# A change to a kernel

A Trainium2 kernel in raw Bass. Each change is traced through the code before it is run; then its result is given, and at the end why.

## The inputs

From the reference program:

~~~python
kernel_name = 'mk_vit_tower_d1_tok_img768_r4_41cbb2'
~~~

The reference program's inputs, by name, type and shape:

~~~text
x: float32 [64, 3, 224, 224]
L0_tok_W: float32 [192, 768]
L0_tok_b: float32 [192]
L0_tok_class_token: float32 [1, 192]
L0_tok_pos_embed: float32 [197, 192]
L0_attn_w_qkv: float32 [192, 576]
L0_attn_w_proj: float32 [192, 192]
L0_attn_b_proj: float32 [192]
L0_ffn_gumbel_weights: float32 [3]
L0_ffn_n1l_g: float32 [192]
L0_ffn_n1l_b: float32 [192]
L0_ffn_n1s_g: float32 [192]
L0_ffn_n1s_b: float32 [192]
L0_ffn_w_qkv: float32 [192, 576]
L0_ffn_w_proj: float32 [192, 192]
L0_ffn_b_proj: float32 [192]
L0_ffn_n2l_g: float32 [192]
L0_ffn_n2l_b: float32 [192]
L0_ffn_n2s_g: float32 [192]
L0_ffn_n2s_b: float32 [192]
L0_ffn_w_fc1: float32 [192, 768]
L0_ffn_b_fc1: float32 [768]
L0_ffn_w_fc2: float32 [768, 192]
L0_ffn_b_fc2: float32 [192]
~~~

## The kernel

This version passes the check below. Parts that the changes do not touch are left out, as marked.

~~~python
import concourse.bass as bass
from concourse import mybir
from contextlib import ExitStack
import numpy as np
B, NTOK, D = 64, 197, 192
HEADS, HD = 12, 16
HID = 4 * D
NP, PS, CH, IMG = 14, 16, 3, 224
T = 99
TI = 2 * T
TP = 2 * TI
PAIRS = B // 2
LARGE = PAIRS // 2
HC = HID // 128
NPASS = 5
KEEP_CH = [D, D // 2, D // 3]
KEEP_HEADS = [HEADS, HEADS // 2, HEADS // 3]
IMW = 2 * PS + IMG * NP
EPS = 1e-5
HT_SLOTS = 9
def attention(x):
    steps = []
    for k in range(12):
        steps.append((x, "score", k))
        if k >= 2 and k % 2 == 0:
            steps.append((x, "pv", k // 2 - 1))
# ... lines 27 to 36 stand in the diff
    out, j = [], 0
    for i, s in enumerate(a):
        out.append(s)
        while j < len(b) and (j + 1) * len(a) <= (i + 1) * len(b):
            out.append(b[j])
            j += 1
    return out + b[j:]
def mlp(branches):
    steps = []
    for n in range(branches):
# ... lines 47 to 70 stand in the diff
    x, what, n = step
    if what == "tok":
        return {"tok_made": 1, f"bank_read{turn}": 1}
    if what in ("xT", "v", "back", "proj", "mrow", "fc1", "fc2"):
# ... lines 75 to 86 left out
    if what in SCORE_STEPS:
# ... lines 88 to 90 left out
    if what == "norm":
        s = {"stats_ready": 2, "var_ready": 1, "rstd_ready": 1, "xn_ready": 1}
# ... lines 93 to 117 stand in the diff
            if what == "ot":
                self.turn[step] = self.turn[(x, "pv", 2 * n)]
# ... lines 120 to 131 left out
        self.per = so_far
        self.end = {k: self.start.get(k, 0) + self.count * so_far.get(k, 0) for k in {**start, **so_far}}
    def value(self, name, inside, it):
        base = self.start.get(name, 0) + inside
        per = self.per.get(name, 0)
        if self.count == 1 or per == 0:
            return base
        return (it - self.first) * per + base
# ... lines 140 to 145 stand in the diff
def make_phases():
    phases, start = [], dict(LEAD)
# ... lines 148 to 157 left out
def build(nc, I, out):
# ... lines 159 to 161 left out
    with ExitStack() as ctx:
        def sb(name, shape, dt=f32):
            return ctx.enter_context(nc.sbuf_tensor(name, shape, dt))
# ... lines 165 to 167 left out
        pos = sb("pos", [T, 2, D])
        w_tok = sb("w_tok", [2 * CH * PS, PS // 2, D])
        w_in = {x: sb(f"w_in_{x}", [128, NPASS, 3 * D], f32r) for x in "ab"}
        w_out = {x: sb(f"w_out_{x}", [128, NPASS, D], f32r) for x in "ab"}
# ... lines 172 to 175 left out
        const_out = {x: sb(f"const_out_{x}", [T, D]) for x in "ab"}
        const_fc2 = sb("const_fc2", [T, D])
# ... lines 178 to 186 stand in the diff
        fc1_raw = sb("fc1_raw", [128, HC])
        img = sb("img", [2 * CH * PS, IMW])
        xn = {x: sb(f"xn_{x}", [T, 4, D]) for x in "ab"}
        parts = {x: sb(f"parts_{x}", [128, 4 * 2 * D]) for x in "ab"}
        xT = {x: sb(f"xT_{x}", [128, 3, TP], f32r) for x in "ab"}
        qk_hi = {x: sb(f"qk_hi_{x}", [128, 3, TP]) for x in "ab"}
        q_st = {x: sb(f"q_st_{x}", [128, 6, TP], f32r) for x in "ab"}
        k_st = {x: sb(f"k_st_{x}", [128, 6, TP], f32r) for x in "ab"}
        vt = {x: sb(f"vt_{x}", [T, 4, HEADS, 32]) for x in "ab"}
# ... lines 196 to 201 stand in the diff
        stats = {x: sb(f"stats_{x}", [T, 4, 6]) for x in "ab"}
        mv = {x: sb(f"mv_{x}", [T, 4, 2]) for x in "ab"}
        ve = {x: sb(f"ve_{x}", [T, 2, 4]) for x in "ab"}
        rstd = {x: sb(f"rstd_{x}", [T, 2, 4]) for x in "ab"}
        rden = {x: sb(f"rden_{x}", [T, 4, HEADS]) for x in "ab"}
        carrier = sb("carrier", [1, 1 + len(LEAD)])
        neg_max = sb("neg_max", [T, 4, HEADS])
        max_rows = sb("max_rows", [HEADS, TP], f32r)
        xs = {x: parts[x][0:T, :].rearrange("p (t n) -> p t n", t=4) for x in "ab"}
# ... lines 211 to 216 stand in the diff
        names = sorted({n for p in phases for n in p.end})
        sem = {n: ctx.enter_context(nc.semaphore(n)) for n in names}
# ... lines 219 to 221 left out
        setup_done = ctx.enter_context(nc.semaphore("setup_done"))
        setup_link = ctx.enter_context(nc.semaphore("setup_link"))
        def slots(n):
            return stage[:, 0:3 * n].rearrange("p (s n) -> p s n", s=3)
        def raw(n, s):
# ... lines 227 to 236 stand in the diff
                        (rden["a"][0:2, 0, 0:6], I["tok_rows"][:, D:TI])] + [
                            (k_st["b"][64 * e + 48:64 * e + 49, t, :].bitcast(f32), one_row) for e in range(2) for t in range(6)]
            if task == "in_a":
                return [(slots(3 * D), I["w_in_a"])]
            if task == "in_b":
                return [(slots(3 * D), I["w_in_b"]), (gain[:, :], I[f"n1{set_}_g"]), (shift[:, :], I[f"n1{set_}_b"])]
            if task == "out_a":
# ... lines 244 to 260 stand in the diff
                at_load[k, task], at_task[k, task] = n_load, n_task
        def setup_sync(sp, k):
            for task in TASKS[k]:
                if at_task[k, task] > 1:
                    sp.wait_ge(setup_done, at_task[k, task] - 1)
                for dst, src in loads(k, task):
                    sp.dma_start(dst, src).then_inc(setup_in, 16)
        def setup_tensor(pe, k):
            mm = nc.tensor.matmul
            for task in TASKS[k]:
# ... lines 271 to 278 left out
                if task == "in_b":
                    for c in range(3):
                        mm(bank[:, 1, c:c + 1], raw(576, 0)[:, c * 128:(c + 1) * 128], shift[:, 0:1], start=True, stop=False)
                        mm(bank[:, 1, c:c + 1], raw_hi(576)[:, c * 128:(c + 1) * 128], shift[64:128, 1:2], start=False, stop=True)
                    for c, n in ((0, 128), (1, 64)):
# ... lines 284 to 290 stand in the diff
                if task in ("const_a", "const_b"):
                    last = mm(bank[0:T, 3, 0:D], ones[0:1, 0:T], bout_row[:, :], start=True, stop=task == "const_a")
# ... lines 293 to 295 left out
                if task == "fc1":
                    for n in range(phases[k].branches):
                        low = min(KEEP_CH[n], 128)
                        for m in range(HC):
                            at = bank[:, (0, 2, 3)[n], m:m + 1]
                            last = mm(at, stage[0:low, m * 128:(m + 1) * 128], shift[0:low, 0:1], start=True, stop=low < 128)
                            if low == 128:
# ... lines 303 to 309 stand in the diff
        def vbr(c):
# ... lines 311 to 319 stand in the diff
            def link(ins):
                links[0] += 1
                ins.then_inc(setup_link, 1)
# ... lines 323 to 326 left out
                return nc.vector.tensor_tensor(w[64:128, 4, :], raw_hi(n), w[64:128, 1, :].bitcast(f32), ALU.subtract)
            for task in TASKS[k]:
# ... lines 329 to 337 stand in the diff
                                                   pos[:, :, :], ALU.add)
                if task in ("in_a", "in_b"):
# ... lines 340 to 348 left out
                        link(nc.vector.tensor_scalar(q, q, HD ** -0.5, None, ALU.mult))
                    last = store(w_in[task[-1]], 3 * D)
# ... lines 351 to 357 stand in the diff
                        link(nc.vector.tensor_tensor(b2_row[:, :], bank[0:1, 0, 0:D], b2_row[:, :], ALU.mult))
                    link(nc.vector.memset(stage[:, 3 * D:3 * D + 2 * T], 1.0))
# ... lines 360 to 364 left out
                if task == "fc1":
                    for n in range(phases[k].branches):
                        nc.vector.tensor_tensor(bias_fc1[:, n, :], bank[:, (0, 2, 3)[n], 0:HC], fc1_raw[:, :], ALU.add)
                    for s in range(3):
                        link(nc.vector.tensor_scalar(raw(HID, s), raw(HID, s), gain[:, s:s + 1], None, ALU.mult))
# ... lines 370 to 376 stand in the diff
                        at = 0
                        for n in range(3):
# ... lines 379 to 381 left out
                    last = nc.vector.tensor_copy(const_fc2[:, :], bank[0:T, 1, 0:D])
                last.then_inc(setup_done, 1)
        def tok_rows(v):
            nc.vector.tensor_copy(w_fc2[0:2, 0, 0:D - T], rows[0:2, D + T:2 * D])
# ... lines 386 to 396 stand in the diff
                        n += 3 + 1
                    if task == "in_b":
                        n += 3 + 3 + 1
                    if task == "out_a":
                        n += 1
                    if task == "out_b":
# ... lines 403 to 409 stand in the diff
            return nc.tensor.matmul(dst, lhs, rhs, start=first, stop=last)
        def by_feature(dst, x, w, col, width, n0=0, n=TP):
# ... lines 412 to 420 left out
        def unit(n):
            g, i, hp = n // 4, (n // 2) % 2, n % 2
            return g, i, hp, 2 * g + hp
# ... lines 424 to 430 stand in the diff
                for g in range(2):
                    for c in range(CH):
                        p = (g * CH + c) * PS
                        at = PS - g * (PS // 2)
                        sp.dma_start(img[p:p + PS, at:at + NP * IMG].rearrange("p (py w) -> p py w", w=IMG),
                                     I["x"][b, c].rearrange("(py ph) w -> ph py w", ph=PS)).then_inc(sem["img_in"], 16)
# ... lines 437 to 441 left out
                    sp.wait_ge(sem["pv_done"], v)
# ... lines 443 to 457 left out
        def tensor_step(pe, ph, step, it):
# ... lines 459 to 464 left out
            if what == "tok":
                bank_free()
                pe.wait_ge(sem["img_in"], ph.upto("img_in", ("a", "img", n), it))
                for u in range(2):
                    for j in range(PS // 2):
                        at = u * (T - 1) * PS + u * PS + j
                        ins = tile_mm(bank[0:T, t, u * D:(u + 1) * D], img[:, at:at + (T - 1) * PS + 1:PS],
                                      w_tok[:, j, :], j == 0, j == PS // 2 - 1)
                ins.then_inc(sem["tok_made"], 1)
# ... lines 474 to 480 stand in the diff
                ins.then_inc(sem[f"bank_full{t}"], 1)
# ... lines 482 to 490 stand in the diff
                    ins = by_feature(bank[:, t, 0:TP], x, w_fc1, n % HC * 128, KEEP_CH[n // HC])
# ... lines 492 to 495 left out
                ins.then_inc(sem[f"bank_full{t}"], 1)
            if what in SCORE_STEPS:
# ... lines 498 to 500 left out
                pe.wait_ge(sem[f"stack_in_{x}"], ph.upto(f"stack_in_{x}", (x, "stack", 0), it))
# ... lines 502 to 512 left out
                ins.then_inc(sem[f"score_full{t}"], 1)
            if what == "pv":
# ... lines 515 to 525 stand in the diff
                        for e in range(2):
# ... lines 527 to 556 stand in the diff
                    for m in range(HC):
                        ins = tile_mm(bank[0:T, t, u * D:u * D + width], hid[:, (br * HC + m) % HT_SLOTS, tt * T:(tt + 1) * T],
                                      w_fc2[:, m, at:at + width], m == 0, m == HC - 1)
                ins.then_inc(sem[f"bank_full{t}"], 1)
        def full(eng, ph, step, it):
            t = ph.turn[step]
            eng.wait_ge(sem[f"bank_full{t}"], ph.upto(f"bank_full{t}", step, it))
# ... lines 564 to 571 stand in the diff
            if what == "xT" and n % 3 != 1:
                t = full(act, ph, step, it)
                nc.scalar.activation(xT[x][:, n % 3, :], bank[:, t, 0:TP], ACT.Identity).then_inc(sem[f"bank_read{t}"], 1)
# ... lines 575 to 579 left out
            if what == "v":
                t = full(act, ph, step, it)
                nc.scalar.activation(vt[x][:, 2 * n:2 * n + 2, :, 0:HD],
                                     bank[0:T, t, 0:2 * D].rearrange("p (u h d) -> p u h d", u=2, h=HEADS),
                                     ACT.Identity).then_inc(sem[f"bank_read{t}"], 1)
# ... lines 585 to 595 stand in the diff
                nc.scalar.activation(max_rows[:, :], bank[0:HEADS, t, 0:TP], ACT.Identity).then_inc(sem[f"bank_read{t}"], 1)
            if what == "fc1":
                t = full(act, ph, step, it)
# ... lines 599 to 605 stand in the diff
                for i in range(2):
                    st = ("b", "fc2", 2 * ph.branches - 2 + i)
                    act.wait_ge(sem[f"bank_read{ph.turn[st]}"], ph.upto(f"bank_read{ph.turn[st]}", st, it))
# ... lines 609 to 611 left out
                            .then_inc(sem["out_done"], 16)
        def wait_xn(eng, ph, step, it):
            x, _, n = step
            if n == 1:
                st = (x, "back", 3)
                t = ph.turn[st]
                eng.wait_ge(sem[f"bank_read{t}"], ph.upto(f"bank_read{t}", st, it))
            else:
                eng.wait_ge(sem["xn_ready"], ph.upto("xn_ready", (x, "norm", n // 2), it))
        def pool_step(pool, ph, step, it):
            x, what, n = step
            if what == "norm":
# ... lines 624 to 669 stand in the diff
                v.wait_ge(sem["stats_ready"], ph.upto("stats_ready", step, it, 1))
                nc.vector.memset(carrier[:, 0:1], 0.0)
                for tt in range(4):
                    ins = nc.vector.bn_aggr(mv[x][:, tt, :], stats[x][:, tt, :])
                ins.then_inc(sem["stats_ready"], 1)
                v.wait_ge(sem["stats_ready"], ph.upto("stats_ready", step, it, 2))
                var = mv[x][:, :, 1]
                nc.vector.tensor_scalar(ve[x][:, 0, :], var, EPS, None, ALU.add)
# ... lines 678 to 692 stand in the diff
            if what == "qk":
                t = ph.turn[step]
                v.wait_ge(sem["qk_hi_ready"], ph.upto("qk_hi_ready", step, it))
                bias = bias_qk[:, n:n + 1] if x == "b" else 0.0
                nc.vector.scalar_tensor_tensor(qk_lo[x][:, n, :].bitcast(f32r), bank[:, t, 0:TP], bias, qk_hi[x][:, n, :],
                                               ALU.add, ALU.subtract).then_inc(sem[f"bank_read{t}"], 1)
# ... lines 699 to 705 left out
            if what == "ot":
                t = ph.turn[step]
                v.wait_ge(sem["pv_done"], ph.upto("pv_done", (x, "pv", 2 * n + 1), it))
# ... lines 709 to 712 left out
                else:
                    ins = nc.vector.tensor_copy(oT[x][:, n, :], bank[:, t, 0:TP])
# ... lines 715 to 720 stand in the diff
                nc.vector.tensor_tensor(xn[x][:, n, :].rearrange("p (h d) -> p h d", h=HEADS), o[:, :, 0:HD],
                                        rden[x][:, n, :].unsqueeze(2).to_broadcast([T, HEADS, HD]), ALU.mult)\
                    .then_inc(sem[f"bank_read{t}"], 1)
# ... lines 724 to 736 stand in the diff
                    dst, src = x2, y
                nc.vector.tensor_tensor(dst[:, 2 * n:2 * n + 2, :], bank[0:T, t, 0:2 * D].rearrange("p (u n) -> p u n", u=2),
                                        src[:, 2 * n:2 * n + 2, :], ALU.add).then_inc(sem[f"bank_read{t}"], 1)
# ... lines 740 to 756 stand in the diff
                    for step in ph.steps:
# ... lines 758 to 763 left out
        for k, ph in enumerate(phases):
            with nc.Block() as block:
# ... lines 766 to 772 left out
                def _(pool):
                    if k == 0:
                        nc.gpsimd.memset(neg_half[:, :], -0.5).then_inc(init, 1)
                        nc.gpsimd.memset(vt["a"][:, :, :, :], 1.0).then_inc(init, 1)
                        nc.gpsimd.memset(vt["b"][:, :, :, :], 1.0).then_inc(init, 1)
# ... lines 778 to 783 stand in the diff
                    if k == 0:
                        nc.vector.memset(ones[:, :], 1.0).then_inc(init, 1)
                        for at, (name, lead) in enumerate(LEAD.items()):
                            nc.vector.memset(carrier[:, 1 + at:2 + at], 0.0).then_inc(sem[name], lead)
# ... lines 788 to 797 left out
                        act.wait_ge(sem["out_done"], ph.end["out_done"])
# ... lines 799 to 809 left out
    def get(name):
        return np.asarray(inputs[name])
# ... lines 812 to 818 left out
    pos = np.zeros((TI, D), f)
# ... lines 820 to 853 left out
~~~

## The check

Each version is built for the chip and then run in the instruction-level simulator with its race detector on. The run must end, and the outputs must be finite and agree with the reference within bounds. A version can fail by a data race, a semaphore race, a deadlock, NaN or inf, wrong values, a read of memory that it has not written, or a refusal by the build. The simulator fills memory that was never written with NaN and refuses most reads of bytes that still belong to an earlier tile.

## Change 1, to the kernel above

~~~diff
--- before.py
+++ after.py
@@ -27,10 +27,10 @@
             if (k // 2 - 1) % 2 == 1:
                 steps.append((x, "ot", (k // 2 - 1) // 2))
     return steps + [(x, "pv", 5), (x, "ot", 2)]
-def split(x, n):
-    return [(x, "split", n)] + [(x, "xT", 3 * n + c) for c in range(3)]
+def transposes(x, n):
+    return [(x, "xT", 3 * n + c) for c in range(3)]
 def project_in(x):
-    return [(x, "qk", 0), (x, "qk", 1), (x, "qk", 2), (x, "stack", 0), (x, "v", 0), (x, "v", 1)]
+    return transposes(x, 0) + [(x, "qk", c) for c in range(3)] + [(x, "stack", 0), (x, "v", 0), (x, "v", 1)]
 def back(x):
     return [(x, "back", t) for t in range(4)]
 def merge(a, b):
@@ -47,24 +47,37 @@
         steps += [("b", "fc1", n * HC + m) for m in range(HC)]
         steps += [("b", "fc2", 2 * n), ("b", "fc2", 2 * n + 1)]
     return steps
-A_HEAD = [("a", "img", 0), ("a", "tok", 0), ("a", "img", 1)]
-A_IN = [("a", "tok", 1), ("a", "norm", 0)]
-A_OUT = [("a", "proj", 0), ("a", "proj", 1)]
-B_IN = [("b", "norm", 0)] + split("b", 0) + project_in("b")
-B_MAX = [("b", "max", k) for k in range(12)] + [("b", "mrow", 0)]
-B_OUT = [("b", "proj", 0), ("b", "proj", 1), ("b", "norm", 1)]
+def body(branches):
+    att_a, att_b, maxes, fc = attention("a"), attention("b"), [("b", "max", k) for k in range(12)], mlp(branches)
+    def at(att, kind, k):
+        return [s[1:] for s in att].index((kind, k)) + 1
+    a8, b3, b7 = at(att_a, "score", 7), at(att_b, "score", 2), at(att_b, "score", 6)
+    return ([("b", "const", 0)] + project_in("b") + project_in("a") + [("a", "img", 0)]
+            + maxes[:4] + merge(maxes[4:], att_a[:a8]) + [("b", "mrow", 0)] + att_a[a8:]
+            + [("a", "tok", 0), ("a", "img", 1)] + back("a")
+            + att_b[:b3] + [("a", "split", 1)] + att_b[b3:]
+            + back("b") + [("b", "split", 1), ("a", "tok", 1)]
+            + transposes("b", 1) + [("b", "proj", 0), ("b", "proj", 1), ("b", "norm", 1)]
+            + transposes("a", 1) + [("a", "proj", 0), ("a", "proj", 1)]
+            + [("b", "split", 2), ("b", "sum", 0)] + transposes("b", 2) + fc[:2]
+            + [("b", "norm", 0)] + fc[2:4] + [("b", "split", 0)] + fc[4:6]
+            + [("a", "norm", 0), ("a", "split", 0)] + fc[6:] + [("b", "out", 0)])
+A_HEAD = [("a", "img", 0), ("a", "tok", 0), ("a", "img", 1), ("a", "tok", 1), ("a", "norm", 0), ("a", "split", 0)]
+B_NEXT = [("b", "norm", 0), ("b", "split", 0)]
 def order(kind, branches):
-    att_a, att_b = attention("a"), attention("b")
-    tail = split("b", 2) + mlp(branches) + [("b", "out", 0)]
+    if kind == "first":
+        return A_HEAD
+    steps = body(branches)
     if kind == "a":
-        return A_HEAD + A_IN + split("a", 0) + project_in("a") + att_a + back("a") + split("a", 1) + A_OUT
+        return [s for s in steps if s[0] == "a" or s in B_NEXT]
     if kind == "b":
-        return B_IN + B_MAX + att_b + back("b") + split("b", 1) + B_OUT + tail
-    cut = [att_b.index(("b", "ot", g)) + 1 for g in (0, 1)]
-    return (A_HEAD + B_IN + A_IN + split("a", 0) + project_in("a") + B_MAX + att_a
-            + att_b[:cut[0]] + back("a") + att_b[cut[0]:cut[1]] + split("a", 1) + att_b[cut[1]:]
-            + back("b") + split("b", 1) + B_OUT + A_OUT + tail)
-PHASES = [("a", 0, 1, -1), ("ab", 1, LARGE, 0), ("ab", 3, PAIRS - LARGE - 1, LARGE), ("b", 3, 1, PAIRS - 1)]
+        return [s for s in steps if s[0] == "b" and s not in B_NEXT]
+    if kind == "last":
+        return [s for s in steps if s not in A_HEAD]
+    return steps
+PHASES = [("first", 0, 1, -2), ("a", 0, 1, -1), ("ab", 1, LARGE, 0), ("ab", 3, PAIRS - LARGE - 2, LARGE),
+          ("last", 3, 1, PAIRS - 2), ("b", 3, 1, PAIRS - 1)]
+LARGE_PHASE, SMALL = 2, 3
 BANK_STEPS = ("tok", "xT", "qk", "v", "pv", "back", "proj", "mrow", "fc1", "fc2")
 SCORE_STEPS = ("score", "max")
 def signals(step, turn):
@@ -93,25 +106,29 @@
         if (x, n) == ("a", 0):
             s["hb_ready"] = 1
         if (x, n) == ("b", 0):
-            s.update(y_ready=1, yb_ready=1)
-        if (x, n) == ("b", 1):
-            s.update(f_half=1, f_ready=1)
+            s.update(y_ready=1, hc_ready=1)
         return s
     if what == "split":
-        return {"hi_ready": 1, "split_done": 3}
+        return {"hi_ready": 1, f"split_done_{x}": 3}
+    if what == "sum":
+        return {"f_half": 1, "f_ready": 1}
+    if what == "const":
+        return {"yb_ready": 1}
     if what == "stack":
         return {f"stack_in_{x}": 24 * 16}
     if what == "out":
         return {"out_done": 4 * 16}
     raise KeyError(what)
-LEAD = {"out_done": 1, "f_ready": 1}
+LEAD = {"out_done": 1}
 class Phase:
     def __init__(self, spec, start):
         self.kind, self.branches, self.count, self.first = spec
         self.steps = order(self.kind, self.branches)
         self.start = dict(start)
         self.turn, self.before, self.after = {}, {}, {}
-        banks = scores = probs = 0
+        self.pos = {step: i for i, step in enumerate(self.steps)}
+        self.weights = [step for step in self.steps if step[1] == "score"]
+        banks = scores = 0
         so_far = {}
         for step in self.steps:
             x, what, n = step
@@ -140,6 +157,14 @@
     def upto(self, name, step, it, k=None):
         inside = self.after[step].get(name, 0) if k is None else self.before[step].get(name, 0) + k
         return self.value(name, inside, it)
+    def seen(self, name, by, step, it, k=None):
+        if by in self.pos and self.pos[by] < self.pos[step]:
+            return self.upto(name, by, it, k)
+        if self.count == 1:
+            return self.start.get(name) or None
+        inside = self.after[by].get(name, 0) if k is None else self.before[by].get(name, 0) + k
+        assert self.start[name] + inside > self.per[name]
+        return self.value(name, inside - self.per[name], it)
     def ahead(self, name, step, it):
         v = self.value(name, self.before[step].get(name, 0), it)
         return None if isinstance(v, int) and v == 0 else v
@@ -178,9 +203,6 @@
         gain = sb("gain", [128, 3])
         shift = sb("shift", [128, 3])
         v_bias = sb("v_bias", [128, 2])
-        rows = sb("rows", [3, 2 * D])
-        bout_row = sb("bout_row", [1, D])
-        b2_row = sb("b2_row", [1, D])
         gum_row = sb("gum_row", [1, 3])
         gum_col = sb("gum_col", [3, 1])
         gum_all = sb("gum_all", [128, 3])
@@ -196,6 +218,7 @@
         probs = sb("probs", [T, 4, 2, TP])
         h = sb("h", [T, 4, D])
         h2 = sb("h2", [T, 4, D])
+        h2c = sb("h2c", [T, 4, D])
         y = sb("y", [T, 4, D])
         x2 = sb("x2", [T, 4, D])
         hid = sb("hid", [128, HT_SLOTS, TP])
@@ -211,6 +234,9 @@
         qk_lo = {x: parts[x][:, 0:3 * TP].rearrange("p (c n) -> p c n", c=3) for x in "ab"}
         oT = qk_hi
         stage = hid[:, :, :].rearrange("p s n -> p (s n)")
+        rows = hid[0:3, 7, 0:2 * D]
+        bout_row = hid[0:1, 6, 0:D]
+        b2_row = hid[0:1, 6, D:2 * D]
         one_row = hid[0:1, HT_SLOTS - 1, :]
         score_ps = ctx.enter_context(nc.psum_tensor("score_ps", [128, 4, 512], f32))
         bank = ctx.enter_context(nc.psum_tensor("bank", [128, 4, 512], f32))
@@ -227,10 +253,10 @@
             return stage[:, s * n:(s + 1) * n]
         def raw_hi(n):
             return stage[64:128, n:2 * n]
-        TASKS = {0: ["tok", "in_a", "out_a", "const_a"], 1: ["in_b", "out_b", "const_b", "fc1", "fc2"],
-                 2: ["in_b", "out_b", "const_b", "fc1", "fc2"], 3: []}
+        B_TASKS = ["in_b", "out_b", "const_b", "fc1", "fc2"]
+        TASKS = {0: ["tok", "in_a", "out_a", "const_a"], 1: [], 2: B_TASKS, 3: B_TASKS, 4: [], 5: []}
         def loads(k, task):
-            set_ = "l" if k == 1 else "s"
+            set_ = "l" if k == LARGE_PHASE else "s"
             if task == "tok":
                 return [(w_tok[:, :, :], I["w_tok"]), (pos[:, :, :], I["pos"]), (ident[:, :], I["ident"]),
                         (rows[0:2, 0:D], I["cls_b"]), (rows[0:2, D:D + D], I["tok_rows"][:, 0:D]),
@@ -244,17 +270,17 @@
                 return [(slots(D), I["w_out_a"]), (bout_row[:, :], I["b_out_a"])]
             if task == "out_b":
                 more = [(rows[:, 0:D], I["keep_cols"]), (hid[0:3, 3, 0:3 * 128], I["keep_rows"]),
-                        (gum_col[:, :], I["gum_col"])] if k == 2 else []
+                        (gum_col[:, :], I["gum_col"])] if k == SMALL else []
                 return [(slots(D), I["w_out_b"]), (bout_row[:, :], I["b_out_b"]), (b2_row[:, :], I["b_fc2"])] + more
             if task == "fc1":
                 return [(slots(HID), I["w_fc1"]), (gain[:, :], I[f"n2{set_}_g"]), (shift[:, :], I[f"n2{set_}_b"]),
                         (fc1_raw[:, :], I["b_fc1"])]
             if task == "fc2":
                 return [(stage[:, 0:HC * D].rearrange("p (m n) -> p m n", m=HC), I["w_fc2"])] + (
-                    [(gum_row[:, :], I["gum_row"])] if k == 2 else [])
+                    [(gum_row[:, :], I["gum_row"])] if k == SMALL else [])
             return []
         at_load, at_task, n_load, n_task = {}, {}, 0, 0
-        for k in range(4):
+        for k in range(len(PHASES)):
             for task in TASKS[k]:
                 n_load += 16 * len(loads(k, task))
                 n_task += 1
@@ -284,7 +310,7 @@
                         at = 2 * D + c * 128
                         mm(bank[128 - n:128, 2, c:c + 1], raw(576, 0)[:, at:at + n], shift[:, 0:1], start=True, stop=False)
                         last = mm(bank[128 - n:128, 2, c:c + 1], raw_hi(576)[:, at:at + n], shift[64:128, 1:2], start=False, stop=True)
-                if task == "out_b" and k == 2:
+                if task == "out_b" and k == SMALL:
                     pe.wait_ge(setup_link, link_at["cols"])
                     for s in range(3):
                         last = mm(bank[:, s, 0:D], hid[0:3, 3, s * 128:(s + 1) * 128], rows[0:3, 0:D], start=True, stop=True)
@@ -303,7 +329,7 @@
                                 last = mm(at, raw_hi(HID)[:, m * 128:(m + 1) * 128], shift[64:128, 1:2], start=False, stop=True)
                 if task == "fc2":
                     last = mm(bank[0:T, 1, 0:D], ones[0:1, 0:T], b2_row[:, :], start=True, stop=True)
-                    if k == 2:
+                    if k == SMALL:
                         last = mm(bank[:, 0, 0:3], ones[:, :], gum_row[:, :], start=True, stop=True)
                 if last is not None:
                     last.then_inc(setup_sums, 1)
@@ -311,9 +337,9 @@
             return stage[(0, 64)[c]:128, 3 * D + c * T:3 * D + (c + 1) * T]
         HAS_SUMS = {"tok", "in_b", "const_a", "const_b", "fc1", "fc2"}
         at_sums, n_sums = {}, 0
-        for k in range(4):
+        for k in range(len(PHASES)):
             for task in TASKS[k]:
-                n_sums += task in HAS_SUMS or (task == "out_b" and k == 2)
+                n_sums += task in HAS_SUMS or (task == "out_b" and k == SMALL)
                 at_sums[k, task] = n_sums
         link_at = {"cols": None}
         def setup_vector(v, k, links):
@@ -329,9 +355,9 @@
                 v.wait_ge(setup_in, at_load[k, task])
                 if task == "tok":
                     link(tok_rows(v))
-                if task == "out_b" and k == 2:
+                if task == "out_b" and k == SMALL:
                     link(nc.vector.tensor_scalar(rows[:, 0:D], rows[:, 0:D], gum_col[:, 0:1], None, ALU.mult))
-                if task in HAS_SUMS or (task == "out_b" and k == 2):
+                if task in HAS_SUMS or (task == "out_b" and k == SMALL):
                     v.wait_ge(setup_sums, at_sums[k, task])
                 if task == "tok":
                     last = nc.vector.tensor_tensor(pos[:, :, :], bank[0:T, 0, 0:2 * D].rearrange("p (u n) -> p u n", u=2),
@@ -351,7 +377,7 @@
                 if task == "out_a":
                     last = store(w_out["a"], D)
                 if task == "out_b":
-                    if k == 2:
+                    if k == SMALL:
                         for s in range(3):
                             link(nc.vector.tensor_tensor(raw(D, s), bank[:, s, 0:D], raw(D, s), ALU.mult))
                         link(nc.vector.tensor_tensor(bout_row[:, :], bank[0:1, 0, 0:D], bout_row[:, :], ALU.mult))
@@ -370,7 +396,7 @@
                     last = store(w_fc1, HID)
                 if task == "fc2":
                     src = stage[:, 0:HC * D].rearrange("p (m n) -> p m n", m=HC)
-                    if k == 1:
+                    if k == LARGE_PHASE:
                         nc.vector.tensor_copy(w_fc2[:, :, 0:D], src)
                     else:
                         link(nc.vector.tensor_copy(gum_all[:, :], bank[:, 0, 0:3]))
@@ -386,11 +412,11 @@
             return nc.vector.tensor_copy(w_fc2[0:2, 0, D - T:T], rden["a"][0:2, 0, 0:6])
         def count_links():
             n = 0
-            for k in range(4):
+            for k in range(len(PHASES)):
                 for task in TASKS[k]:
                     if task == "tok":
                         n += 1
-                    if task == "out_b" and k == 2:
+                    if task == "out_b" and k == SMALL:
                         link_at["cols"] = n + 1
                         n += 1 + 5
                     if task == "in_a":
@@ -403,7 +429,7 @@
                         n += 1 + 2 + 1
                     if task == "fc1":
                         n += 3 + 1
-                    if task == "fc2" and k == 2:
+                    if task == "fc2" and k == SMALL:
                         n += 1
         count_links()
         def tile_mm(dst, lhs, rhs, first, last):
@@ -424,7 +450,7 @@
         def sync_step(sp, ph, step, it):
             x, what, n = step
             if what == "img":
-                b = n if ph.kind == "a" else sp.snap(2 * (it + 1) + n)
+                b = 2 * (it + 2) + n if ph.count == 1 else sp.snap(2 * (it + 2) + n)
                 made = ph.ahead("tok_made", step, it)
                 if made is not None:
                     sp.wait_ge(sem["tok_made"], made)
@@ -474,7 +500,7 @@
             if what == "xT":
                 bank_free()
                 s = (x, "split", n // 3)
-                pe.wait_ge(sem["split_done"], ph.upto("split_done", s, it))
+                pe.wait_ge(sem[f"split_done_{x}"], ph.seen(f"split_done_{x}", s, step, it))
                 c = n % 3
                 for tt in range(4):
                     ins = nc.tensor.transpose(bank[:, t, tt * T:(tt + 1) * T], xs[x][:, tt, c * 128:(c + 1) * 128], ident[0:T, 0:T])
@@ -482,9 +508,7 @@
             if what in ("qk", "v", "proj", "fc1"):
                 bank_free()
                 which = {"qk": 0, "v": 0, "proj": 1, "fc1": 2}[what]
-                for c in range(3):
-                    st = (x, "xT", 3 * which + c)
-                    pe.wait_ge(sem[f"bank_read{ph.turn[st]}"], ph.upto(f"bank_read{ph.turn[st]}", st, it))
+                wait_read(pe, ph, [(x, "xT", 3 * which + c) for c in range(3)], it, t)
                 if what == "qk":
                     ins = by_feature(bank[:, t, 0:TP], x, w_in[x], n * 128, D)
                 if what == "fc1":
@@ -515,11 +539,9 @@
                 g, i = n // 2, n % 2
                 if i == 0:
                     bank_free()
-                for hp in range(2):
-                    st = (x, "score", 2 * n + hp)
-                    pe.wait_ge(sem[f"score_read{ph.turn[st]}"], ph.upto(f"score_read{ph.turn[st]}", st, it))
-                st = (x, "v", i)
-                pe.wait_ge(sem[f"bank_read{ph.turn[st]}"], ph.upto(f"bank_read{ph.turn[st]}", st, it))
+                for s, st in {ph.turn[st]: st for st in ((x, "score", 2 * n), (x, "score", 2 * n + 1))}.items():
+                    pe.wait_ge(sem[f"score_read{s}"], ph.upto(f"score_read{s}", st, it))
+                wait_read(pe, ph, [(x, "v", i)], it, t if i == 0 else None)
                 for u in range(2):
                     keys = T - u
                     for hp in range(2):
@@ -527,30 +549,26 @@
                             qd = 2 * hp + e
                             ins = tile_mm(bank[32 * qd:32 * qd + 32, t, i * TI:(i + 1) * TI],
                                           vt[x][0:keys, 2 * i + u, 4 * g + qd, :],
-                                          probs[0:keys, (2 * n + hp) % 4, e, u * TI:(u + 1) * TI], u == 0, u == 1)
+                                          probs[0:keys, ph.weights.index((x, "score", 2 * n + hp)) % 4, e, u * TI:(u + 1) * TI],
+                                          u == 0, u == 1)
                 ins.then_inc(sem["pv_done"], 1)
             if what == "back":
                 bank_free()
-                st = (x, "ot", 2)
-                pe.wait_ge(sem[f"bank_read{ph.turn[st]}"], ph.upto(f"bank_read{ph.turn[st]}", st, it))
+                wait_read(pe, ph, [(x, "ot", 2)], it, t)
                 for g in range(3):
                     ins = nc.tensor.transpose(bank[0:T, t, g * 128:(g + 1) * 128], oT[x][:, g, n * T:(n + 1) * T], ident[:, :])
                 ins.then_inc(sem[f"bank_full{t}"], 1)
             if what == "mrow":
                 bank_free()
-                for k in (10, 11):
-                    st = ("b", "max", k)
-                    pe.wait_ge(sem[f"score_read{ph.turn[st]}"], ph.upto(f"score_read{ph.turn[st]}", st, it))
+                st = ("b", "max", 11)
+                pe.wait_ge(sem[f"score_read{ph.turn[st]}"], ph.upto(f"score_read{ph.turn[st]}", st, it))
                 for tt in range(4):
                     ins = nc.tensor.transpose(bank[0:HEADS, t, tt * T:(tt + 1) * T], neg_max[:, tt, :], ident[0:T, 0:T])
                 ins.then_inc(sem[f"bank_full{t}"], 1)
             if what == "fc2":
                 bank_free()
                 br, i = n // 2, n % 2
-                st = ("b", "fc1", br * HC + HC - 1)
-                for m in range(HC):
-                    st = ("b", "fc1", br * HC + m)
-                    pe.wait_ge(sem[f"bank_read{ph.turn[st]}"], ph.upto(f"bank_read{ph.turn[st]}", st, it))
+                wait_read(pe, ph, [("b", "fc1", br * HC + m) for m in range(HC)], it, t)
                 width, at = KEEP_CH[br], sum(KEEP_CH[:br])
                 for u in range(2):
                     tt = 2 * i + u
@@ -564,8 +582,20 @@
             return t
         def scalar_step(act, ph, step, it):
             x, what, n = step
+            if (x, what, n) == ("b", "norm", 0):
+                wait_read(act, ph, [("a", "proj", i) for i in range(2)], it)
+                val = ph.ahead("f_half", step, it)
+                if val is not None:
+                    act.wait_ge(sem["f_half"], val)
+                nc.scalar.activation(h2c[:, :, :], h2[:, :, :], ACT.Identity).then_inc(sem["hc_ready"], 1)
             if what == "split":
                 wait_xn(act, ph, step, it)
+                if n == 1:
+                    act.wait_ge(sem[f"stack_in_{x}"], ph.upto(f"stack_in_{x}", (x, "stack", 0), it))
+                else:
+                    st = (x, "xT", 5 if n == 2 or x == "a" else 8)
+                    if st in ph.pos:
+                        act.wait_ge(sem[f"bank_full{ph.turn[st]}"], ph.upto(f"bank_full{ph.turn[st]}", st, it))
                 nc.scalar.activation(xs[x][:, :, 0:128].bitcast(f32r), xn[x][:, :, 0:128], ACT.Identity)
                 nc.scalar.activation(xs[x][:, :, 192:256].bitcast(f32r), xn[x][:, :, 128:D], ACT.Identity)\
                     .then_inc(sem["hi_ready"], 1)
@@ -585,11 +615,16 @@
             if what == "score":
                 t = ph.turn[step]
                 act.wait_ge(sem[f"score_full{t}"], ph.upto(f"score_full{t}", step, it))
-                v = ph.upto("pv_done", (x, "pv", (n - 4) // 2), it) if n >= 4 else ph.ahead("pv_done", step, it)
+                w = ph.weights.index(step)
+                if w >= 4:
+                    x4, _, n4 = ph.weights[w - 4]
+                    v = ph.upto("pv_done", (x4, "pv", n4 // 2), it)
+                else:
+                    v = ph.ahead("pv_done", step, it)
                 if v is not None:
                     act.wait_ge(sem["pv_done"], v)
                 func, bias = (ACT.Square, 1.0) if x == "a" else (ACT.Exp, 0.0)
-                nc.scalar.activation(probs[:, n % 4, :, :], score_ps[0:T, 2 * t:2 * t + 2, 0:TP], func, bias=bias)\
+                nc.scalar.activation(probs[:, w % 4, :, :], score_ps[0:T, 2 * t:2 * t + 2, 0:TP], func, bias=bias)\
                     .then_inc(sem[f"score_read{t}"], 1)
             if what == "mrow":
                 t = full(act, ph, step, it)
@@ -599,7 +634,8 @@
                 if n >= HT_SLOTS:
                     for i in range(2):
                         st = ("b", "fc2", 2 * ((n - HT_SLOTS) // HC) + i)
-                        act.wait_ge(sem[f"bank_full{ph.turn[st]}"], ph.upto(f"bank_full{ph.turn[st]}", st, it))
+                        if ph.turn[st] != t:
+                            act.wait_ge(sem[f"bank_full{ph.turn[st]}"], ph.upto(f"bank_full{ph.turn[st]}", st, it))
                 nc.scalar.activation(hid[:, n % HT_SLOTS, :], bank[:, t, 0:TP], ACT.Gelu,
                                      bias=bias_fc1[:, n // HC, n % HC:n % HC + 1]).then_inc(sem[f"bank_read{t}"], 1)
             if what == "out":
@@ -624,46 +660,50 @@
                 pool.wait_ge(sem["var_ready"], ph.upto("var_ready", step, it))
                 nc.gpsimd.tensor_tensor(rstd[x][:, :, :], ve[x][:, :, :], neg_half[:, :].rearrange("p (a b) -> p a b", a=2),
                                         ALU.pow).then_inc(sem["rstd_ready"], 1)
-                if (x, n) == ("a", 0):
+                if x == "a":
                     pool.wait_ge(sem["xn_ready"], ph.upto("xn_ready", step, it))
-                    nc.gpsimd.tensor_tensor(h[:, :, :], h[:, :, :], const_out["a"][:, :].unsqueeze(1).to_broadcast([T, 4, D]),
+                    val = ph.ahead("hc_ready", step, it)
+                    if val is not None:
+                        pool.wait_ge(sem["hc_ready"], val)
+                    nc.gpsimd.tensor_tensor(h2[:, :, :], h[:, :, :], const_out["a"][:, :].unsqueeze(1).to_broadcast([T, 4, D]),
                                             ALU.add).then_inc(sem["hb_ready"], 1)
-                if (x, n) == ("b", 0):
-                    pool.wait_ge(sem["y_ready"], ph.upto("y_ready", step, it))
-                    nc.gpsimd.tensor_tensor(y[:, :, :], y[:, :, :], const_out["b"][:, :].unsqueeze(1).to_broadcast([T, 4, D]),
-                                            ALU.add).then_inc(sem["yb_ready"], 1)
-                if (x, n) == ("b", 1):
-                    pool.wait_ge(sem["xn_ready"], ph.upto("xn_ready", step, it))
-                    nc.gpsimd.tensor_tensor(x2[:, :, :], x2[:, :, :], h2[:, :, :], ALU.add).then_inc(sem["f_half"], 1)
-                    pool.wait_ge(sem["f_half"], ph.upto("f_half", step, it))
-                    nc.gpsimd.tensor_tensor(x2[:, :, :], x2[:, :, :], const_fc2[:, :].unsqueeze(1).to_broadcast([T, 4, D]),
-                                            ALU.add).then_inc(sem["f_ready"], 1)
+            if what == "const":
+                pool.wait_ge(sem["y_ready"], ph.seen("y_ready", ("b", "norm", 0), step, it))
+                nc.gpsimd.tensor_tensor(y[:, :, :], y[:, :, :], const_out["b"][:, :].unsqueeze(1).to_broadcast([T, 4, D]),
+                                        ALU.add).then_inc(sem["yb_ready"], 1)
+            if what == "sum":
+                pool.wait_ge(sem["xn_ready"], ph.upto("xn_ready", ("b", "norm", 1), it))
+                pool.wait_ge(sem["hc_ready"], ph.seen("hc_ready", ("b", "norm", 0), step, it))
+                nc.gpsimd.tensor_tensor(x2[:, :, :], x2[:, :, :], h2c[:, :, :], ALU.add).then_inc(sem["f_half"], 1)
+                pool.wait_ge(sem["f_half"], ph.upto("f_half", step, it))
+                nc.gpsimd.tensor_tensor(x2[:, :, :], x2[:, :, :], const_fc2[:, :].unsqueeze(1).to_broadcast([T, 4, D]),
+                                        ALU.add).then_inc(sem["f_ready"], 1)
             if what == "split":
                 pool.wait_ge(sem["hi_ready"], ph.upto("hi_ready", step, it))
                 nc.gpsimd.tensor_tensor(xs[x][:, :, 128:192].bitcast(f32r), xn[x][:, :, 0:64], xs[x][:, :, 0:64], ALU.subtract)\
-                    .then_inc(sem["split_done"], 1)
+                    .then_inc(sem[f"split_done_{x}"], 1)
                 nc.gpsimd.tensor_tensor(xs[x][:, :, 256:320].bitcast(f32r), xn[x][:, :, 64:128], xs[x][:, :, 64:128], ALU.subtract)\
-                    .then_inc(sem["split_done"], 1)
+                    .then_inc(sem[f"split_done_{x}"], 1)
                 nc.gpsimd.tensor_tensor(xs[x][:, :, 320:384].bitcast(f32r), xn[x][:, :, 128:D], xs[x][:, :, 192:256], ALU.subtract)\
-                    .then_inc(sem["split_done"], 1)
+                    .then_inc(sem[f"split_done_{x}"], 1)
         def vector_step(v, ph, step, it):
             x, what, n = step
             if what == "tok":
                 t = ph.turn[step]
                 v.wait_ge(sem["tok_made"], ph.upto("tok_made", step, it))
+                val = ph.ahead("hb_ready", step, it)
+                if val is not None:
+                    v.wait_ge(sem["hb_ready"], val)
                 nc.vector.tensor_tensor(h[:, 2 * n:2 * n + 2, :], bank[0:T, t, 0:2 * D].rearrange("p (u n) -> p u n", u=2),
                                         pos[:, :, :], ALU.add).then_inc(sem[f"bank_read{t}"], 1)
             if what == "norm":
                 src = {("a", 0): h, ("b", 0): h2, ("b", 1): x2}[x, n]
                 if (x, n) == ("a", 0):
-                    wait_own(v, ph, [("a", "tok", i) for i in range(2)], it)
+                    wait_read(v, ph, [("a", "tok", i) for i in range(2)], it)
                 if (x, n) == ("b", 0):
-                    for s in range(4):
-                        val = ph.ahead(f"bank_read{s}", ph.steps[0], it)
-                        if val is not None:
-                            v.wait_ge(sem[f"bank_read{s}"], val)
+                    wait_read(v, ph, [("a", "proj", i) for i in range(2)], it)
                 if (x, n) == ("b", 1):
-                    wait_own(v, ph, [("b", "proj", i) for i in range(2)], it)
+                    wait_read(v, ph, [("b", "proj", i) for i in range(2)], it)
                 for tt in range(4):
                     ins = nc.vector.bn_stats(stats[x][:, tt, :], src[:, tt, :])
                 ins.then_inc(sem["stats_ready"], 1)
@@ -678,15 +718,16 @@
                 two = (1.0 + EPS, EPS * EPS) if (x, n) == ("b", 0) else (1.0, EPS)
                 nc.vector.tensor_scalar(ve[x][:, 1, :], var, two[0], two[1], ALU.mult, ALU.add).then_inc(sem["var_ready"], 1)
                 v.wait_ge(sem["rstd_ready"], ph.upto("rstd_ready", step, it))
+                read_xn(v, ph, step, it)
+                for tt in range(4):
+                    ins = nc.vector.tensor_scalar(xn[x][:, tt, :], src[:, tt, :], mv[x][:, tt, 0:1], rstd[x][:, 1, tt:tt + 1],
+                                                  ALU.subtract, ALU.mult)
+                ins.then_inc(sem["xn_ready"], 1)
                 if (x, n) == ("b", 0):
                     for tt in range(4):
                         ins = nc.vector.tensor_scalar(y[:, tt, :], src[:, tt, :], mv[x][:, tt, 0:1], rstd[x][:, 0, tt:tt + 1],
                                                       ALU.subtract, ALU.mult)
                     ins.then_inc(sem["y_ready"], 1)
-                for tt in range(4):
-                    ins = nc.vector.tensor_scalar(xn[x][:, tt, :], src[:, tt, :], mv[x][:, tt, 0:1], rstd[x][:, 1, tt:tt + 1],
-                                                  ALU.subtract, ALU.mult)
-                ins.then_inc(sem["xn_ready"], 1)
             if what == "xT" and n % 3 == 1:
                 t = full(v, ph, step, it)
                 nc.vector.tensor_copy(xT[x][:, 1, :], bank[:, t, 0:TP]).then_inc(sem[f"bank_read{t}"], 1)
@@ -715,6 +756,8 @@
                 ins.then_inc(sem[f"bank_read{t}"], 1)
             if what == "back":
                 t = full(v, ph, step, it)
+                if n == 0:
+                    read_xn(v, ph, step, it)
                 o = bank[0:T, t, 0:3 * 128].rearrange("p (h d) -> p h d", h=HEADS)
                 nc.vector.reciprocal(rden[x][:, n, :], o[:, :, HD]).then_inc(sem["rden_ready"], 1)
                 v.wait_ge(sem["rden_ready"], ph.upto("rden_ready", step, it))
@@ -724,13 +767,10 @@
             if what == "proj":
                 t = full(v, ph, step, it)
                 if x == "a":
-                    v.wait_ge(sem["hb_ready"], ph.upto("hb_ready", ("a", "norm", 0), it))
-                    val = ph.ahead("f_ready", step, it)
-                    if val is not None:
-                        v.wait_ge(sem["f_ready"], val)
-                    dst, src = h2, h
+                    v.wait_ge(sem["hb_ready"], ph.seen("hb_ready", ("a", "norm", 0), step, it))
+                    dst = src = h2
                 else:
-                    v.wait_ge(sem["yb_ready"], ph.upto("yb_ready", ("b", "norm", 0), it))
+                    v.wait_ge(sem["yb_ready"], ph.upto("yb_ready", ("b", "const", 0), it))
                     val = ph.ahead("out_done", step, it)
                     if val is not None:
                         v.wait_ge(sem["out_done"], val)
@@ -740,17 +780,21 @@
             if what == "fc2":
                 t = full(v, ph, step, it)
                 br, i = n // 2, n % 2
-                v.wait_ge(sem["f_ready"], ph.upto("f_ready", ("b", "norm", 1), it))
+                v.wait_ge(sem["f_ready"], ph.upto("f_ready", ("b", "sum", 0), it))
                 if br:
-                    wait_own(v, ph, [("b", "fc2", n - 2)], it)
+                    wait_read(v, ph, [("b", "fc2", n - 2)], it)
                 w = KEEP_CH[br]
                 acc = x2[:, 2 * i:2 * i + 2, 0:w]
                 nc.vector.tensor_tensor(acc, bank[0:T, t, 0:2 * D].rearrange("p (u n) -> p u n", u=2)[:, :, 0:w],
                                         acc, ALU.add).then_inc(sem[f"bank_read{t}"], 1)
-        def wait_own(eng, ph, steps, it):
-            for st in steps:
-                t = ph.turn[st]
-                eng.wait_ge(sem[f"bank_read{t}"], ph.upto(f"bank_read{t}", st, it))
+        def read_xn(eng, ph, step, it):
+            val = ph.ahead(f"split_done_{step[0]}", step, it)
+            if val is not None:
+                eng.wait_ge(sem[f"split_done_{step[0]}"], val)
+        def wait_read(eng, ph, steps, it, free=None):
+            for t, st in {ph.turn[st]: st for st in steps}.items():
+                if t != free:
+                    eng.wait_ge(sem[f"bank_read{t}"], ph.upto(f"bank_read{t}", st, it))
         def run(eng, ph, do):
             if ph.count > 1:
                 with eng.Fori(ph.first, ph.first + ph.count) as it:
@@ -778,6 +822,8 @@
                         nc.gpsimd.memset(img[:, :], 0.0).then_inc(init, 1)
                         nc.gpsimd.memset(one_row, 1.0).then_inc(init, 1)
                         pool.wait_ge(init, 6)
+                    if TASKS[k]:
+                        pool.wait_ge(setup_done, at_task[k, TASKS[k][-1]])
                     run(pool, ph, pool_step)
                 @block.vector
                 def _(v):
~~~

### Trace

1. Hunks in order.
- `split`/`transposes`/`project_in`: the split step is separated from its transposes.
- `body`/`order`/`PHASES`: six phases, software-pipelined. A's tokens run two pairs ahead, and B's first norm and split one pair ahead.
- Signals: `split_done_a/b`, `hc_ready`, new steps `sum` and `const`; `LEAD` loses `f_ready`. `weights` and `pos` are added, and `seen` gives counts from the previous trip.
- `rows`, `bout_row` and `b2_row` move into `hid` slots 7 and 6; `h2c` is new.
- TASKS are renumbered to phases 2 and 3, with `SMALL`/`LARGE_PHASE`.
- Image index, `xT` wait, `wait_read` dedup, probs slots by `weights`, one `mrow` wait.
- Scalar: `h2c` copy, split guards. Pool: `h2 = h + const`, `const`, `sum`, setup wait. Vector: `read_xn`, y after xn, `h2` in place.

2. Pairs and phases. PAIRS = 32, LARGE = 16. `first` has it = -2 and loads images 0, 1. `a` has it = -1 and loads 2, 3. `ab` trips 0..15 load pairs 2..17; trips 16..29 (count 14) load pairs 18..31, last image 2*31+1 = 63. `last` (it = 30) drops A_HEAD but keeps B_NEXT and runs A for pair 31, B for pair 30. `b` (31) drops B_NEXT. Every pair gets each step once. `body(0)` only slices an empty list.

3. Does B's norm for pair 16, done in phase 2 before the small weights load, use the wrong set? It computes only xn and y; gain and shift are used in setup. `const_out["b"]` is added by `const`, first in the next trip, after `pool.wait_ge(setup_done, at_task[k, TASKS[k][-1]])`. That line closes it, and likewise `const_out["a"]` in phase 0.

4. Overlay in hid. A slot is 396 columns, so slot 6 starts at 2376, slot 7 at 2772, slot 8 (`one_row`) at 3168. The stage's largest use is `slots(HID)`, 2304 columns; `slots(3 * D)` takes 1728; keep_rows in slot 3 ends at 1188+384 = 1572. `bout_row` 0:192 and `b2_row` 192:384 fit slot 6, `rows` 384 columns fit slot 7. `b2_row`, loaded in `out_b`, survives `fc1` (2304 < 2376) until `fc2`. Operands still start at partition 0. SBUF: `h2c` adds 4*192*4 = 3072 B; removed are 1536+768+768 = 3072 B. No growth.

5. `seen` values. `hb_ready`: start 2 at phase 2, per 1, inside 1, so trip 0 waits 2, a middle trip adds one each. `split_done_a`: 3 + 6 = 9 at the start, per 6, after split 0 inside 6, so trip 0 waits 9. `split_done_b`: start 3, per 9, inside 9, wait 3. `hc_ready` and `y_ready` start 1, wait 1. Each names exactly the previous trip's signal, and the assertion holds. For count 1 (`a`, `last`, `b`) `start` is returned, correct since the producer lies later or in an earlier phase.

6. h, h2, h2c. Pool writes h2 at A's norm after `xn_ready` of that norm and `hc_ready` ahead. Could Vector still read h2 for y of B's norm? That y precedes A's norm on Vector, whose queue is FIFO, so A's `xn_ready` covers it. Next A proj waits `hb_ready`, then adds in place. Scalar's copy waits the two proj reads and `f_half` ahead, so `sum` has finished with the old h2c. `tok` overwrites h only after `hb_ready` ahead. The `f_ready` wait dropped from proj protected h2 from a reader that now reads h2c, so nothing is lost.

7. xn and xs. `back` at n == 0 and every norm call `read_xn`, waiting for all earlier splits of that tower; Pool's three increments follow `hi_ready`, so Scalar's reads are covered too. For xs, split 1 overwrites `qk_lo`, which the stack DMA reads: `stack_in` upto closes it. Split 2 of B and split 0 of A wait for `xT` 5; split 0 of B waits for `xT` 8. TensorE matmuls complete in program order, so that covers the earlier transposes. In `first` and B's part of `a` no reader exists yet, and `if st in ph.pos` skips.

8. Score turns. att_a up to score 7 has 12 steps; merged with maxes 4..11: m4 s0 m5 s1 s2 m6 pv0 m7 s3 s4 m8 pv1 m9 ot0 s5 m10 s6 m11 pv2 s7. With two alternating slots m10 and m11 both take slot 0, m8 slot 1. Is m8 seen by `mrow`, which now waits only for m11? m8 precedes m11 on Vector, whose completion increment follows strict FIFO; the kernel relies on the same when only the last of four `bn_stats` increments. Phase `b` runs maxes alone, m10 in slot 0 and m11 in slot 1: the same argument. For pv0, s0 and s1 share slot 1; the dict keeps s1, the later count.

9. Probs. 24 weights per trip (12 in `a`, `b`), divisible by 4. Slot reuse at w = 12 (b score 0) waits for A's pv 4, which read scores 8 and 9. w < 4 waits all earlier pv. The matmul uses the same `weights.index % 4`, so reader and writer agree.

10. `wait_read` keeps the last step per bank and skips `free`. The skipped bank is the one `bank_free()` covers; its body is left out, but its use before an overwrite requires all earlier reads of that bank. In `fc1`, skipping `bank_full` of the same bank is covered by `full`, a later count on the same semaphore.

11. Interleaving in banks. `mrow` falls between pv 2 and pv 3 of A, which share a bank. `ot` takes its turn from the dictionary; the line for odd pv is left out, so this rests open. Nothing printed contradicts it.

12. x2 and y. `sum` waits B's norm 1 `xn_ready`, adds h2c, waits `f_half`, adds `const_fc2`; fc2 waits `f_ready`. proj waits `yb_ready` of `const` and `out_done`. y is rewritten on Vector after B's norm 1, which waits with `wait_read` for the two proj that read it.

13. Deadlock. Every wait names an earlier step, the previous trip, or a chain inside one step. Sync: stack b, stack a, img 0 (earlier tok), mrow (its `bank_read`), img 1 (tok 0, which needs only img 0). Vector's `read_xn` at B's norm 0 needs split 2, earlier on Scalar and Pool. No cycle. New ahead waits in loops are positive from the first trip, so removing the `f_ready` lead leaves no zero wait.

14. Weighing. No printed line gives a fault. The riskiest new access is Pool's write of h2 at A's norm beside Scalar's copy and Vector's reads; `pool.wait_ge(sem["hc_ready"], val)` with the `xn_ready` wait closes it. What remains is the unprinted lines (among them the turn of odd pv). The forecast is a pass.

Verdict before the run: it passes the check (chance of passing: 77 in 100).

### Result

The version passed the check.

## Why change 1 passed

A near version read memory that it had not written, or went out of bounds:

~~~text
RuntimeError: Attempt to read data for sbuf tensor const_out_b (id: 20) accessed memory that's uninitialized
~~~

From that version to this one (the hunks that bear on the fault; 9 others are left out):

~~~diff
--- before.py
+++ after.py
@@ -53,5 +53,5 @@
         return [s[1:] for s in att].index((kind, k)) + 1
     a8, b3, b7 = at(att_a, "score", 7), at(att_b, "score", 2), at(att_b, "score", 6)
-    return (project_in("b") + project_in("a") + [("a", "img", 0)]
+    return ([("b", "const", 0)] + project_in("b") + project_in("a") + [("a", "img", 0)]
             + maxes[:4] + merge(maxes[4:], att_a[:a8]) + [("b", "mrow", 0)] + att_a[a8:]
             + [("a", "tok", 0), ("a", "img", 1)] + back("a")
@@ -107,10 +107,12 @@
             s["hb_ready"] = 1
         if (x, n) == ("b", 0):
-            s.update(y_ready=1, yb_ready=1, hc_ready=1)
+            s.update(y_ready=1, hc_ready=1)
         return s
     if what == "split":
         return {"hi_ready": 1, f"split_done_{x}": 3}
     if what == "sum":
-        return {"f_ready": 1}
+        return {"f_half": 1, "f_ready": 1}
+    if what == "const":
+        return {"yb_ready": 1}
     if what == "stack":
         return {f"stack_in_{x}": 24 * 16}
@@ -590,4 +583,10 @@
         def scalar_step(act, ph, step, it):
             x, what, n = step
+            if (x, what, n) == ("b", "norm", 0):
+                wait_read(act, ph, [("a", "proj", i) for i in range(2)], it)
+                val = ph.ahead("f_half", step, it)
+                if val is not None:
+                    act.wait_ge(sem["f_half"], val)
+                nc.scalar.activation(h2c[:, :, :], h2[:, :, :], ACT.Identity).then_inc(sem["hc_ready"], 1)
             if what == "split":
                 wait_xn(act, ph, step, it)
@@ -661,18 +661,22 @@
                 nc.gpsimd.tensor_tensor(rstd[x][:, :, :], ve[x][:, :, :], neg_half[:, :].rearrange("p (a b) -> p a b", a=2),
                                         ALU.pow).then_inc(sem["rstd_ready"], 1)
-                pool.wait_ge(sem["xn_ready"], ph.upto("xn_ready", step, it))
                 if x == "a":
+                    pool.wait_ge(sem["xn_ready"], ph.upto("xn_ready", step, it))
+                    val = ph.ahead("hc_ready", step, it)
+                    if val is not None:
+                        pool.wait_ge(sem["hc_ready"], val)
                     nc.gpsimd.tensor_tensor(h2[:, :, :], h[:, :, :], const_out["a"][:, :].unsqueeze(1).to_broadcast([T, 4, D]),
                                             ALU.add).then_inc(sem["hb_ready"], 1)
-                if (x, n) == ("b", 0):
-                    pool.wait_ge(sem["y_ready"], ph.upto("y_ready", step, it))
-                    nc.gpsimd.tensor_tensor(y[:, :, :], y[:, :, :], const_out["b"][:, :].unsqueeze(1).to_broadcast([T, 4, D]),
-                                            ALU.add).then_inc(sem["yb_ready"], 1)
-                    nc.gpsimd.tensor_tensor(h2c[:, :, :], h2[:, :, :], const_fc2[:, :].unsqueeze(1).to_broadcast([T, 4, D]),
-                                            ALU.add).then_inc(sem["hc_ready"], 1)
+            if what == "const":
+                pool.wait_ge(sem["y_ready"], ph.seen("y_ready", ("b", "norm", 0), step, it))
+                nc.gpsimd.tensor_tensor(y[:, :, :], y[:, :, :], const_out["b"][:, :].unsqueeze(1).to_broadcast([T, 4, D]),
+                                        ALU.add).then_inc(sem["yb_ready"], 1)
             if what == "sum":
                 pool.wait_ge(sem["xn_ready"], ph.upto("xn_ready", ("b", "norm", 1), it))
                 pool.wait_ge(sem["hc_ready"], ph.seen("hc_ready", ("b", "norm", 0), step, it))
-                nc.gpsimd.tensor_tensor(x2[:, :, :], x2[:, :, :], h2c[:, :, :], ALU.add).then_inc(sem["f_ready"], 1)
+                nc.gpsimd.tensor_tensor(x2[:, :, :], x2[:, :, :], h2c[:, :, :], ALU.add).then_inc(sem["f_half"], 1)
+                pool.wait_ge(sem["f_half"], ph.upto("f_half", step, it))
+                nc.gpsimd.tensor_tensor(x2[:, :, :], x2[:, :, :], const_fc2[:, :].unsqueeze(1).to_broadcast([T, 4, D]),
+                                        ALU.add).then_inc(sem["f_ready"], 1)
             if what == "split":
                 pool.wait_ge(sem["hi_ready"], ph.upto("hi_ready", step, it))
@@ -767,5 +771,5 @@
                     dst = src = h2
                 else:
-                    v.wait_ge(sem["yb_ready"], ph.seen("yb_ready", ("b", "norm", 0), step, it))
+                    v.wait_ge(sem["yb_ready"], ph.upto("yb_ready", ("b", "const", 0), it))
                     val = ph.ahead("out_done", step, it)
                     if val is not None:
@@ -819,4 +823,6 @@
                         nc.gpsimd.memset(one_row, 1.0).then_inc(init, 1)
                         pool.wait_ge(init, 6)
+                    if TASKS[k]:
+                        pool.wait_ge(setup_done, at_task[k, TASKS[k][-1]])
                     run(pool, ph, pool_step)
                 @block.vector
~~~

The likeliest break was `const_out["b"]`. Phase `a` runs B's first norm a phase early, because `order("a")` keeps `B_NEXT`, yet `TASKS` gives that phase `1: []`; `const_b` first runs in phase 2.

In the near version Pool's norm for `("b", 0)` itself added `const_out["b"]` to `y`. In phase `a` no instruction had written that tensor, whatever the schedule, and the message names `const_out_b`. The same block read `const_fc2` two lines later, also still unwritten; that read is not run, the error came first.

Here the addition is the separate step `("b", "const", 0)`. It is not in `B_NEXT`, so phase `a` drops it and it first runs in phase 2. There `pool.wait_ge(setup_done, at_task[k, TASKS[k][-1]])` puts it behind the setup. `h2c` became a plain copy of `h2` on Scalar, and `const_fc2` is added in `sum`, which phase `a` also drops. `seen("y_ready", ...)` makes `const` wait for the previous trip's `y`.

The rule, that memory must be written before it is read, comes from the message and the check. That `fc2` writes `const_fc2` comes from the code; the line that writes `const_out["b"]` is not printed, and the task `const_b` is taken as its writer from its name and from its place in `TASKS`. That the wait alone would not have sufficed follows from `1: []`; it is not run.

On a chip. No chip run of this version is shown, and a pass in the simulator leaves that open.

The trace in hindsight. The forecast was right. Step 3 decided it: it places the first `const` after the setup wait, though it asked about the wrong weight set rather than unwritten memory.

Step 3, "It computes only xn and y", is false: Scalar's part of B's norm also writes `h2c`. Step 13, "which needs only img 0", is false: PE's `tok` also calls `bank_free()`. Step 13, "Every wait names an earlier step, the previous trip, or a chain inside one step", also leaves out Pool's new wait on `setup_done`, which names a setup task. None of these changes the verdict.

The phase and image counts, the 3072 B balance, the `seen` values and the merge order recount correctly.

Step 11, on the unprinted turn of odd `pv`, and step 10, on the unprinted `bank_free`, were left partly open; the pass settles them for the simulator. Step 8 also leans on the unprinted score turn and `max` code.

To carry over. When a step is pulled into an earlier phase by software pipelining, check for every constant it reads which phase's setup writes it, and that the reading engine waits for that setup.
